# A change to a kernel

A Trainium2 kernel in raw Bass. Each change is traced through the code before it is run; then its result is given, and at the end why.

## The inputs

From the reference program:

~~~python
kernel_name = 'mk_dlrm_tower_d1_rec_r8_6da897'
~~~

The reference program's inputs, by name, type and shape:

~~~text
dense_ctx: float32 [2048, 16]
ids: int32 [2048, 39]
tbl_0: float32 [125000, 16]
tbl_1: float32 [125000, 16]
tbl_2: float32 [1250, 16]
tbl_3: float32 [125000, 16]
tbl_4: float32 [1000, 16]
tbl_5: float32 [1250, 16]
tbl_6: float32 [12500, 16]
tbl_7: float32 [1000, 16]
tbl_8: float32 [1000, 16]
tbl_9: float32 [125000, 16]
tbl_10: float32 [1250, 16]
tbl_11: float32 [1250, 16]
tbl_12: float32 [12500, 16]
tbl_13: float32 [1000, 16]
tbl_14: float32 [12500, 16]
tbl_15: float32 [1000, 16]
tbl_16: float32 [125000, 16]
tbl_17: float32 [125000, 16]
tbl_18: float32 [12500, 16]
tbl_19: float32 [12500, 16]
tbl_20: float32 [125000, 16]
tbl_21: float32 [1000, 16]
tbl_22: float32 [12500, 16]
tbl_23: float32 [12500, 16]
tbl_24: float32 [125000, 16]
tbl_25: float32 [12500, 16]
tbl_26: float32 [12500, 16]
tbl_27: float32 [12500, 16]
tbl_28: float32 [1250, 16]
tbl_29: float32 [12500, 16]
tbl_30: float32 [1000, 16]
tbl_31: float32 [1250, 16]
tbl_32: float32 [12500, 16]
tbl_33: float32 [1250, 16]
tbl_34: float32 [1000, 16]
tbl_35: float32 [12500, 16]
tbl_36: float32 [1000, 16]
tbl_37: float32 [1000, 16]
tbl_38: float32 [125000, 16]
W_top1: float32 [272, 512]
b_top1: float32 [512]
W_top2: float32 [512, 256]
b_top2: float32 [256]
W_top3: float32 [256, 1]
L0_rec_w0: float32 [39, 39, 128]
L0_rec_w1: float32 [39, 64, 128]
L0_rec_w2: float32 [39, 64, 128]
L0_rec_b0: float32 [128]
L0_rec_b1: float32 [128]
L0_rec_b2: float32 [128]
~~~

## The kernel

This version passes the check below.

~~~python
from contextlib import ExitStack
import concourse.bass as bass
from concourse import mybir
P = 128
B = 2048
F = 39
D = 16
S = 128
HALF = S // 2
BT = B // P
LANES = 4
Q = D // LANES
CHUNK = LANES * P
CHUNKS = BT * Q
ROT = 3
STACKED = 4
PARTS = ((32, 96, 0), (0, 32, 1), (96, 128, 1))
ROWS0 = ROT * F
ROTATIONS = list(range((F + 1) // 2))
T0 = -(-len(ROTATIONS) // ROT)
ROWS = F + ROT * T0
T1 = (F + 1) // 2
I0 = (T0 + 1) // 2
TILES0 = [tuple(range(2 * j, min(2 * j + 2, T0))) for j in range(I0)]
I1 = T1 // 2
PRODS = 8
HIS = 6
LOS = 4
SPREAD_PLACE = 6
TRANSPOSE_PLACE = 13
STACK_PLACE = 18
ROT_PLACE = 3
DIRECT1_PLACE = 2
RELU2_PLACE = 1
MAPS1_PLACE = 5
DIRECT0_PLACE = 5
GATHER_PLACE = 3
SUM_PLACE = 7
QUARTERS = [range(F * i // 4, F * (i + 1) // 4) for i in range(4)]
LAG = 3
H1 = 512
H2 = 256
DENSE = 16
BANDS = (0, 32, 64)
BANDED = 80
M1 = H1 // P
M2 = H2 // P
NB = 512
BLOCKS = B // NB
ALU = mybir.AluOpType
ACT = mybir.ActivationFunctionType
F32 = mybir.dt.float32
I32 = mybir.dt.int32
F32R = mybir.dt.float32r
WHOLE, V, G = "whole", "V", "G"
KINDS1 = [V, G, WHOLE, G, V, G, WHOLE, G, V, WHOLE]
KINDS2 = [V, G, WHOLE, G, V, WHOLE, G, G, V, G]
MID = "TT0T000"
HEAD2 = I1 - MID.count("T")
LAYER1 = [(1, j, kind) for j, kind in enumerate(KINDS1)]
LAYER0 = [(0, j, WHOLE) for j in range(I0)]
LAYER2 = [(2, j, kind) for j, kind in enumerate(KINDS2)]
HEAD, TAIL = LAYER2[:HEAD2], LAYER2[HEAD2:]
MIDDLE = [(TAIL if x == "T" else LAYER0)[MID[:i].count(x)] for i, x in enumerate(MID)]
ITEMS = LAYER1 + MIDDLE + HEAD
FIRST_ITEMS = LAYER1 + LAYER0 + HEAD
LAST_ITEMS = LAYER1 + TAIL + HEAD + TAIL
TWICE = len(TAIL)
def count(items, kinds):
    return sum(kind in kinds for _, _, kind in items)
NI = len(ITEMS)
NS = count(ITEMS, (V, G))
STORED = (WHOLE, G)
NP = count(ITEMS, STORED)
WHOLE1, WHOLE2 = ([j for _, j, kind in layer if kind == WHOLE] for layer in (LAYER1, LAYER2))
SPLIT1, SPLIT2 = ([j for _, j, kind in layer if kind != WHOLE] for layer in (LAYER1, LAYER2))
ALL = (WHOLE, V, G)
assert KINDS1[STACKED] != WHOLE and KINDS2[STACKED] != WHOLE
assert Q % 2 == 0 and NP * Q % PRODS == 0 and NS * Q % HIS == 0 and NS * Q % LOS == 0 and len(TAIL) == 3
assert 2 * H1 <= len(SPLIT1) * 2 * S and M1 * H2 <= len(SPLIT2) * 2 * S
def wait_past(eng, sem, value):
    if not isinstance(value, int) or value > 0:
        eng.wait_ge(sem, value)
def before(c, kinds=ALL):
    start = count(LAYER0, kinds)
    if isinstance(c, int) and c == 0:
        return start
    return start + count(FIRST_ITEMS, kinds) + count(ITEMS, kinds) * (c - 1)
def items_of(c):
    if isinstance(c, int):
        return LAYER0 if c < 0 else FIRST_ITEMS if c == 0 else LAST_ITEMS if c == CHUNKS - 1 else ITEMS
    return ITEMS
def upto(c, k, kinds=ALL):
    own = count(items_of(c)[:k + 1], kinds)
    return own if isinstance(c, int) and c < 0 else before(c, kinds) + own
def at(c, layer, j, late=False):
    where = [k for k, item in enumerate(items_of(c)) if item[:2] == (layer, j)]
    return where[-1 if late else 0]
def place(items, k):
    return k - len(TAIL) if items is FIRST_ITEMS else k
def back(c, k, n, kinds=ALL):
    while True:
        for i in range(k - 1, -1, -1):
            n -= items_of(c)[i][2] in kinds
            if n == 0:
                return c, i
        if isinstance(c, int) and c < 0:
            return None
        c, k = c - 1, len(items_of(c - 1))
def rows_of(j):
    first = 4 * j - (j > STACKED)
    if j == STACKED:
        return (first, first + 2), (first + 1, first + 2)
    return (first, first + 1), (first + 2, first + 3)
def dlrm_tower(nc, tables, ids, dense_t, ident, w0a, w0b, w1_whole, w2_whole, w_split, cin_bias, wt1, wt1d, bt1,
               wt2, bt2, wt3, x0rows, logits, out):
    with ExitStack() as ctx:
        def sb(name, shape, dt=F32):
            return ctx.enter_context(nc.sbuf_tensor(name, shape, dt))
        def ps(name, shape, dt=F32):
            return ctx.enter_context(nc.psum_tensor(name, shape, dt))
        def sem(name):
            return ctx.enter_context(nc.semaphore(name))
        ident_sb = sb("ident_sb", [P, P])
        w0_sb = sb("w0_sb", [P, T0, S])
        w1_sb = sb("w1_sb", [P, 2 * len(WHOLE1), S])
        w2_sb = sb("w2_sb", [P, 2 * len(WHOLE2), S])
        w_hi = sb("w_hi", [P, NS, 2, S], F32R)
        w_lo = sb("w_lo", [P, NS, 2, S], F32R)
        cb_sb = sb("cb_sb", [P, 3])
        wt3_sb = sb("wt3_sb", [P, M2])
        bt1_sb = sb("bt1_sb", [P, M1])
        bt2_sb = sb("bt2_sb", [P, M2])
        ids_sb = sb("ids_sb", [P, F], I32)
        emb = sb("emb", [P, F, D])
        emb_rot = sb("emb_rot", [P, D, ROWS0])
        x0stack = sb("x0stack", [ROWS0, CHUNK])
        x0rot = sb("x0rot", [P, T0, CHUNK])
        x0rep = sb("x0rep", [P, TWICE + I1, 2, CHUNK])
        prod = sb("prod", [P, PRODS, 2, CHUNK])
        hi = sb("hi", [P, HIS, 2, CHUNK], F32R)
        lo = sb("lo", [P, LOS, 2, CHUNK], F32R)
        direct = sb("direct", [P, 2, 2, CHUNK])
        lanesum = sb("lanesum", [P, 2, CHUNK // 2])
        logit = sb("logit", [P, 2, P])
        ps_v = ps("ps_v", [P, 2, CHUNK])
        maps1 = ps("maps1", [P, CHUNK])
        maps2 = ps("maps2", [P, CHUNK])
        ps_z0 = ps("ps_z0", [P, CHUNK])
        ps_z1 = ps("ps_z1", [P, CHUNK])
        ps_z2 = ps("ps_z2", [P, CHUNK])
        ps_x = ps("ps_x", [P, CHUNK])
        stage0 = prod[:, 0:2, :, :].rearrange("p a b n -> p (a b n)")[:, 0:2 * T0 * S] \
            .rearrange("p (a g m) -> p a g m", a=2, m=S)
        stage = x0rep[:, 0:5, :, :].rearrange("p a b n -> p (a b n)")[:, 0:NS * 2 * S] \
            .rearrange("p (k g m) -> p k g m", g=2, m=S)
        once = x0rep[:, I1 - TWICE:I1, :, :].rearrange("p a b n -> p (a b n)")
        dense_in = x0rot[0:BANDED, 2:6, :].rearrange("p a n -> p (a n)")
        wt1d_in = x0rot[0:BANDED, 6, :]
        dense_st = hi[0:BANDED, 0:2, :, :].rearrange("p a b n -> p (a b n)")
        wt1d_st = hi[0:BANDED, 2, 0, :]
        wt1_sb = once[:, 0:2 * H1].rearrange("p (k m) -> p k m", k=2)
        wt2_sb = x0rot[:, 0:2, :].rearrange("p a n -> p (a n)").rearrange("p (k m) -> p k m", k=M1)
        all_logits = x0rep[:, 3:I1 - TWICE, :, :].rearrange("p a b n -> p (a b n)") \
            .rearrange("p (k n) -> p k n", k=2)
        hidden = x0rep[:, 0:3, :, :].rearrange("p a b n -> p (a b) n")
        y_sb = direct[0:1, :, :, :].rearrange("p a b n -> p (a b n)")
        w1_hi, w1_lo = (w[:, 0:2 * H1 // (2 * S), :, :].rearrange("p k g m -> p (k g m)")
                        .rearrange("p (k m) -> p k m", k=2) for w in (w_hi, w_lo))
        w2_hi, w2_lo = (w[:, NS - M1 * H2 // (2 * S):, :, :].rearrange("p k g m -> p (k g m)")
                        .rearrange("p (k m) -> p k m", k=M1) for w in (w_hi, w_lo))
        logit_hi, logit_lo = hi[:, 3, :, :], lo[:, 0, :, :]
        hidden_hi = hi[:, 4:6, :, :].rearrange("p a b n -> p (a b) n")
        hidden_lo = lo[:, 2:4, :, :].rearrange("p a b n -> p (a b) n")
        ps_h1 = (ps_v[:, 0, :], ps_v[:, 1, :], maps1[:, :], maps2[:, :])
        s_ids = [sem(f"s_ids{i}") for i in range(4)]
        s_cin_w = sem("s_cin_w")
        s_mlp_c = sem("s_mlp_c")
        s_mlp_w = sem("s_mlp_w")
        s_dense = sem("s_dense")
        s_dense_hi = sem("s_dense_hi")
        s_dense_lo = sem("s_dense_lo")
        s_spill = sem("s_spill")
        s_reload = sem("s_reload")
        s_store = sem("s_store")
        s_rot_start = sem("s_rot_start")
        s_rot_next = sem("s_rot_next")
        s_rot = sem("s_rot")
        s_rep = [sem(f"s_rep{j}") for j in range(I1)]
        s_gather = [sem(f"s_gather{i}") for i in range(4)]
        s_w0 = sem("s_w0")
        s_whi = sem("s_whi")
        s_wlo = sem("s_wlo")
        s_spread = sem("s_spread")
        s_xt = sem("s_xt")
        s_stack = sem("s_stack")
        s_prod = sem("s_prod")
        s_hi = sem("s_hi")
        s_lov = sem("s_lov")
        s_log = sem("s_log")
        s_used = sem("s_used")
        s_maps1 = sem("s_maps1")
        s_maps2 = sem("s_maps2")
        s_direct0 = sem("s_direct0")
        s_direct1 = sem("s_direct1")
        s_direct2 = sem("s_direct2")
        s_add = sem("s_add")
        s_sum = sem("s_sum")
        s_h1 = sem("s_h1")
        s_h1r = sem("s_h1r")
        s_h1_lo = sem("s_h1_lo")
        s_mlp_hi = sem("s_mlp_hi")
        s_mlp_lo = sem("s_mlp_lo")
        s_logit_hi = sem("s_logit_hi")
        s_logit_lo = sem("s_logit_lo")
        s_h2 = sem("s_h2")
        s_h2r = sem("s_h2r")
        s_y = sem("s_y")
        s_yc = sem("s_yc")
        s_out = sem("s_out")
        CIN_LOADS = 7
        ADDS = 2 * Q
        block = ctx.enter_context(nc.Block())
        def pair(parity, j):
            return x0rep[:, j + (TWICE if parity and j >= HEAD2 else 0), :, :]
        def wait_lo(eng, c, k):
            kind = items_of(c)[k][2]
            eng.wait_ge(s_lov if kind == V else s_log, upto(c, k, (kind,)))
        def wait_split_free(eng, c, k, buffers):
            past = back(c, k, buffers, (V, G))
            if past:
                eng.wait_ge(s_used, upto(*past))
        def slot_of(q, c, k, kinds, buffers):
            own = count(items_of(c)[:k], kinds)
            if isinstance(c, int) and c < 0:
                return own
            return (before(c if isinstance(c, int) and c == 0 else Q + q, kinds) + own) % buffers
        def split_slot(q, c, k, buffers):
            return slot_of(q, c, k, (V, G), buffers)
        def product_of(q, c, k):
            if items_of(c)[k][2] == V:
                return ps_v[:, :, :]
            return prod[:, slot_of(q, c, k, STORED, PRODS), :, :]
        def make_lo(eng, op, c, q, k, done):
            eng.wait_ge(s_hi, upto(c, k, (V, G)))
            wait_split_free(eng, c, k, LOS)
            low, high = lo[:, split_slot(q, c, k, LOS), :, :], hi[:, split_slot(q, c, k, HIS), :, :]
            product = product_of(q, c, k)
            if items_of(c)[k][1] != STACKED:
                op(low, product, high.bitcast(F32), ALU.subtract).then_inc(done, 1)
                return
            op(low[:, 0, :], product[:, 0, :], high[:, 0, :].bitcast(F32), ALU.subtract)
            op(high[HALF:, 1, :], product[HALF:, 1, :], high[HALF:, 1, :].bitcast(F32), ALU.subtract) \
                .then_inc(done, 1)
        def store_rows(eng, n, parity):
            eng.wait_ge(s_stack, n + 1)
            eng.nop(nofuse=True)
            if not isinstance(n, int) or n > 1:
                eng.wait_ge(s_prod, upto(n - 2, I1 - 1))
                eng.nop(nofuse=True)
            for at_row, rows in ((0, F), (F, ROWS - F)):
                eng.dma_start(x0rows[parity, at_row:at_row + rows, :], x0stack[0:ROT * rows:ROT, :]) \
                    .then_inc(s_store, 16)
        def rotations(eng, n, parity):
            eng.wait_ge(s_store, 32 * (n + 1))
            eng.nop(nofuse=True)
            if not isinstance(n, int) or n > 0:
                c = n - 2
                eng.wait_ge(s_prod, upto(c, at(c, 0, I0 - 1)))
                eng.nop(nofuse=True)
            start = isinstance(n, int) and n == 0
            groups = ((0, T0, s_rot),)
            if start:
                groups = ((0, 2, s_rot_start), (2, 2, s_rot_next), (4, T0 - 4, s_rot))
            for first, tiles, landed in groups:
                rows = x0rows[parity, first:first + 1, :]
                rows = bass.AP(rows.tensor, rows.offset, [[CHUNK, F], [T0 * CHUNK, ROT], [1, tiles * CHUNK]])
                eng.dma_start(x0rot[0:ROWS0, first:first + tiles, :].rearrange("p a n -> p (a n)"),
                              rows).then_inc(landed, 16)
        @block.sync
        def _(sp):
            def replicate(n, parity):
                c = n - 1
                for j in list(range(HEAD2, I1)) + list(range(HEAD2)):
                    if (not isinstance(n, int) or n > 0) and (2, j) in [x[:2] for x in items_of(c)]:
                        sp.wait_ge(s_prod, upto(c, at(c, 2, j)))
                        sp.nop(nofuse=True)
                    for lower, upper, i in PARTS:
                        row, other = rows_of(j)[i]
                        rows = x0rows[parity, row:row + 1, :]
                        into = pair(parity, j)[lower:upper, :, :]
                        if other == row + 1:
                            rows = bass.AP(rows.tensor, rows.offset, [[0, upper - lower], [1, 2 * CHUNK]])
                            into = into.rearrange("p b n -> p (b n)")
                        else:
                            rows = bass.AP(rows.tensor, rows.offset, [[0, upper - lower], [(other - row) * CHUNK, 2],
                                                                      [1, CHUNK]])
                        sp.dma_start(into, rows).then_inc(s_rep[j], 16)
            def spill(t):
                sp.wait_ge(s_add, ADDS * (t + 1))
                sp.nop(nofuse=True)
                sp.dma_start(logits[:, :, bass.ds(P * t, P)], logit[:, :, :]).then_inc(s_spill, 16)
            def load_ids(t, i):
                first, fields = QUARTERS[i][0], len(QUARTERS[i])
                if not isinstance(t, int) or t > 0:
                    sp.wait_ge(s_gather[i], 16 * fields * t)
                    sp.nop(nofuse=True)
                sp.dma_start(ids_sb[:, first:first + fields],
                             ids[bass.ds(t, 1), :, first:first + fields].rearrange("o p f -> (o p) f")) \
                    .then_inc(s_ids[i], 16)
            def step(t, q):
                c = Q * t + q
                replicate(c + 1, (q + 1) % 2)
            for i in range(4):
                load_ids(0, i)
            for dst, src in ((stage, w_split.rearrange("p (k g) m -> p k g m", g=2)),
                             (stage0[:, 0, :, :], w0a), (stage0[:, 1, :, :], w0b),
                             (ident_sb[:, :], ident), (w1_sb[:, :, :], w1_whole),
                             (w2_sb[:, :, :], w2_whole), (cb_sb[:, :], cin_bias)):
                sp.dma_start(dst, src).then_inc(s_cin_w, 16)
            for dst, src in ((wt3_sb[:, :], wt3), (bt1_sb[:, :], bt1), (bt2_sb[:, :], bt2)):
                sp.dma_start(dst, src).then_inc(s_mlp_c, 16)
            for i in range(4):
                load_ids(1, i)
            sp.wait_ge(s_wlo, 1)
            store_rows(sp, 0, 0)
            rotations(sp, 0, 0)
            replicate(0, 0)
            store_rows(sp, 1, 1)
            rotations(sp, 1, 1)
            step(0, 0)
            load_ids(2, 0)
            load_ids(2, 1)
            step(0, 1)
            load_ids(2, 2)
            with sp.Fori(0, BT - 2) as t:
                step(t, 2)
                load_ids(t + 2, 3)
                step(t, 3)
                load_ids(t + 3, 0)
                step(t + 1, 0)
                load_ids(t + 3, 1)
                spill(t)
                step(t + 1, 1)
                load_ids(t + 3, 2)
            for q in range(2, Q):
                step(BT - 2, q)
            step(BT - 1, 0)
            spill(BT - 2)
            for q in range(1, Q - 1):
                step(BT - 1, q)
            end = CHUNKS - 1
            sp.wait_ge(s_prod, upto(end - 1, at(end - 1, 0, I0 - 1)))
            sp.dma_start(dense_in, dense_t).then_inc(s_dense, 16)
            sp.dma_start(wt1d_in, wt1d).then_inc(s_dense, 16)
            sp.dma_start(wt2_sb, wt2.rearrange("(k p) m -> p k m", p=P)).then_inc(s_mlp_w, 16)
            sp.wait_ge(s_prod, upto(end, at(end, 2, I1 - 1)))
            sp.dma_start(wt1_sb, wt1.rearrange("(k p) m -> p k m", p=P)).then_inc(s_mlp_w, 16)
            sp.wait_ge(s_spill, 16 * (BT - 1))
            sp.wait_ge(s_prod, upto(end, at(end, 2, HEAD2 - 1)))
            sp.dma_start(all_logits[:, :, 0:P * (BT - 1)], logits[:, :, 0:P * (BT - 1)]).then_inc(s_reload, 16)
            sp.wait_ge(s_yc, BLOCKS)
            sp.dma_start(out.rearrange("b o -> o b"), y_sb).then_inc(s_out, 16)
            sp.wait_ge(s_out, 16)
        @block.gpsimd
        def _(pool):
            def gather(i, fields):
                for f in fields:
                    pool.indirect_dma_start(
                        emb[:, f, :], None, tables[f][:, :],
                        bass.IndirectOffsetOnAxis(ap=ids_sb[:, f:f + 1], axis=0)).then_inc(s_gather[i], 16)
            def lane_sums(t, q):
                c, half = Q * t + q, CHUNK // 2
                r = direct[:, q % 2, :, :]
                pool.wait_ge(s_direct0, c + 1)
                pool.wait_ge(s_direct1, c + 1)
                pool.wait_ge(s_direct2, c + 1)
                done = ADDS * t + (2 * q - 1 if q else 0)
                wait_past(pool, s_add, done)
                if q == 0:
                    pool.tensor_tensor(lanesum[:, :, :], r[:, :, 0:half], r[:, :, half:], ALU.add) \
                        .then_inc(s_add, 1)
                    pool.wait_ge(s_add, done + 1)
                else:
                    pool.tensor_tensor(lanesum[:, :, :], lanesum[:, :, :], r[:, :, 0:half], ALU.add) \
                        .then_inc(s_add, 1)
                    pool.wait_ge(s_add, done + 1)
                    pool.tensor_tensor(lanesum[:, :, :], lanesum[:, :, :], r[:, :, half:], ALU.add) \
                        .then_inc(s_add, 1)
                    pool.wait_ge(s_add, done + 2)
                pool.sem_inc(s_sum, 1)
                if q == Q - 1:
                    last = isinstance(t, int) and t == BT - 1
                    if last:
                        pool.wait_ge(s_prod, upto(c, at(c, 2, HEAD2 - 1)))
                    else:
                        wait_past(pool, s_spill, 16 * t)
                    pool.tensor_tensor(all_logits[:, :, P * t:] if last else logit[:, :, :],
                                       lanesum[:, :, 0:P], lanesum[:, :, P:half], ALU.add).then_inc(s_add, 1)
            def step(t, q, tile=None, i=None):
                c = Q * t + q
                items = items_of(c)
                mine = [k for k, (_, _, kind) in enumerate(items) if kind == G]
                start, summed = GATHER_PLACE if q == 2 else 0, SUM_PLACE
                fields = list(QUARTERS[i]) if tile is not None else []
                for n, k in enumerate(mine):
                    if n == summed and (not isinstance(c, int) or c > 0):
                        lane_sums(*((t, q - 1) if q else (t - 1, Q - 1)))
                    if n == start and fields:
                        pool.wait_ge(s_ids[i], 16 * (tile + 1))
                        pool.nop(nofuse=True)
                        pool.wait_ge(s_spread, ROT * tile)
                        pool.nop(nofuse=True)
                    make_lo(pool, pool.tensor_tensor, c, q, k, s_log)
                    if n >= start and fields:
                        take = -(-len(fields) // (len(mine) - n))
                        gather(i, fields[:take])
                        fields = fields[take:]
                assert not fields
            for i in range(4):
                pool.wait_ge(s_ids[i], 16)
                gather(i, QUARTERS[i])
            pool.wait_ge(s_spread, ROT)
            for i in range(2):
                pool.wait_ge(s_ids[i], 32)
                gather(i, QUARTERS[i])
            step(0, 0, 1, 2)
            step(0, 1, 1, 3)
            with pool.Fori(0, BT - 2) as t:
                step(t, 2, t + 2, 0)
                step(t, 3, t + 2, 1)
                step(t + 1, 0, t + 2, 2)
                step(t + 1, 1, t + 2, 3)
            step(BT - 2, 2)
            step(BT - 2, 3)
            for q in range(Q - 1):
                step(BT - 1, q)
            step(BT - 1, Q - 1)
            lane_sums(BT - 1, Q - 1)
        @block.vector
        def _(dve):
            def wait_prod_free(c, k):
                if items_of(c)[k][2] == V:
                    past = back(c, k, 1, (V,))
                    if past:
                        wait_lo(dve, *past)
                    return
                past = back(c, k, PRODS, STORED)
                if past is None:
                    return
                if items_of(past[0])[past[1]][2] == WHOLE:
                    dve.wait_ge(s_used, upto(*past))
                else:
                    wait_lo(dve, *past)
            def twice(x):
                return x[:, None, :].broadcast_to([P, 2, CHUNK])
            def rotate(n, j, out):
                if j == 0:
                    dve.wait_ge(s_xt, n + 1)
                start = isinstance(n, int) and n == 0
                if start and j == 0:
                    dve.wait_ge(s_rot_start, 16)
                if start and j == 1:
                    dve.wait_ge(s_rot_next, 16)
                if j == (2 if start else 0):
                    dve.wait_ge(s_rot, 16 * (n + 1))
                tiles = len(TILES0[j])
                nc.vector.tensor_tensor(out[0:ROWS0, 0:tiles, :],
                                        ps_x[0:ROWS0, None, :].broadcast_to([ROWS0, tiles, CHUNK]),
                                        x0rot[0:ROWS0, 2 * j:2 * j + tiles, :], ALU.mult).then_inc(s_prod, 1)
            def product(c, q, k):
                layer, j, _ = items_of(c)[k]
                out = product_of(q, c, k)
                wait_prod_free(c, k)
                if layer == 0:
                    rotate(c + 1, j, out)
                    return
                chunk, parity, maps, made = c, q % 2, maps1, s_maps1
                if layer == 2:
                    maps, made = maps2, s_maps2
                    if j >= HEAD2 and k < at(c, 2, 0):
                        chunk, parity = c - 1, (q + 1) % 2
                if j == 0:
                    dve.wait_ge(made, 2 * (c + 1))
                dve.wait_ge(s_rep[j], 48 * (chunk + 1))
                nc.vector.tensor_tensor(out, pair(parity, j), twice(maps), ALU.mult) \
                    .then_inc(s_prod, 1)
            def step(t, q, late):
                c = Q * t + q
                items = items_of(c)
                for k, (layer, j, kind) in enumerate(items):
                    waits = items is LAST_ITEMS and (layer, j) == (2, 0)
                    while late and (late[0][3] <= k or waits or kind == V):
                        ago, q1, k1, _ = late.pop(0)
                        make_lo(dve, nc.vector.tensor_tensor, c - ago, q1, k1, s_lov)
                    product(c, q, k)
                    if kind == V:
                        late.append((0, q, k, k + LAG))
                return [(ago + 1, q1, k1, due - len(items)) for ago, q1, k1, due in late]
            dve.wait_ge(s_cin_w, 16 * CIN_LOADS)
            nc.vector.tensor_tensor(w0_sb[:, :, :], stage0[:, 0, :, :], stage0[:, 1, :, :], ALU.add) \
                .then_inc(s_w0, 1)
            dve.wait_ge(s_whi, 1)
            dve.wait_ge(s_gather[3], 16 * len(QUARTERS[3]))
            nc.vector.tensor_tensor(w_lo[:, :, :, :], stage, w_hi[:, :, :, :].bitcast(F32),
                                    ALU.subtract).then_inc(s_wlo, 1)
            dve.wait_ge(s_w0, 1)
            for j in range(I0):
                rotate(0, j, product_of(0, -1, j))
            late = []
            for q in range(Q):
                late = step(0, q, late)
            with dve.Fori(1, BT - 1) as t:
                for q in range(Q):
                    late = step(t, q, late)
            for q in range(Q):
                late = step(BT - 1, q, late)
            end = CHUNKS - 1
            for _, q, k, _ in late:
                make_lo(dve, nc.vector.tensor_tensor, end, q, k, s_lov)
            def subtract(dst, x, x_hi, done):
                nc.vector.tensor_tensor(dst, x, x_hi.bitcast(F32), ALU.subtract).then_inc(done, 1)
            dve.wait_ge(s_dense_hi, 2)
            low, last = slice(BANDS[1], BANDS[1] + DENSE), slice(BANDS[2], BANDS[2] + DENSE)
            subtract(dense_st[low, :], dense_in[low, :], dense_st[low, :], s_dense_lo)
            subtract(wt1d_st[last, :], wt1d_in[last, :], wt1d_st[last, :], s_dense_lo)
            dve.wait_ge(s_mlp_hi, 1)
            subtract(w1_lo, wt1_sb, w1_hi, s_mlp_lo)
            dve.wait_ge(s_mlp_hi, 2)
            subtract(w2_lo, wt2_sb, w2_hi, s_mlp_lo)
            def mlp(n):
                wait_past(dve, s_h2, M2 * n)
                for m in range(M1):
                    dve.wait_ge(s_h1r, 2 * (M1 * n + m + 1))
                    subtract(hidden_lo[:, m, :], hidden[:, m, :], hidden_hi[:, m, :], s_h1_lo)
                if not isinstance(n, int) or n < BLOCKS - 1:
                    dve.wait_ge(s_logit_hi, n + 1)
                    subtract(logit_lo, all_logits[:, :, bass.ds(NB * n + NB, NB)], logit_hi, s_logit_lo)
            mlp(0)
            with dve.Fori(1, BLOCKS - 1) as n:
                mlp(n)
            mlp(BLOCKS - 1)
        @block.scalar
        def _(act):
            def spread(t):
                for i in range(4):
                    act.wait_ge(s_gather[i], 16 * len(QUARTERS[i]) * (t + 1))
                wait_past(act, s_xt, Q * t)
                for i in range(ROT):
                    nc.scalar.activation(emb_rot[:, :, i:ROWS0:ROT].rearrange("p d f -> p f d"),
                                         emb[:, :, :], ACT.Copy).then_inc(s_spread, 1)
            def spread_first():
                for n, fields in enumerate(QUARTERS):
                    first, end = fields[0], fields[-1] + 1
                    act.wait_ge(s_gather[n], 16 * len(fields))
                    for i in range(ROT):
                        last = nc.scalar.activation(
                            emb_rot[:, :, ROT * first + i:ROT * end:ROT].rearrange("p d f -> p f d"),
                            emb[:, first:end, :], ACT.Copy)
                        if n == len(QUARTERS) - 1:
                            last.then_inc(s_spread, 1)
            def stack_copy(n):
                act.wait_ge(s_xt, n + 1)
                wait_past(act, s_store, 32 * n)
                nc.scalar.activation(x0stack[:, :], ps_x[0:ROWS0, :], ACT.Copy).then_inc(s_stack, 1)
            def relu_maps(z, layer, rows, maps, contracted, done):
                act.wait_ge(s_used, contracted)
                for half in (0, HALF):
                    nc.scalar.activation(maps[half:half + HALF, :], z[rows:rows + HALF, :], ACT.Relu,
                                         bias=cb_sb[rows:rows + HALF, layer:layer + 1]).then_inc(done, 1)
            def relu_direct(z, layer, rows, parity, done):
                nc.scalar.activation(direct[rows:rows + HALF, parity, 0, :], z[rows:rows + HALF, :], ACT.Relu,
                                     bias=cb_sb[rows:rows + HALF, layer:layer + 1]).then_inc(done, 1)
            def relu2(c, parity, contracted):
                act.wait_ge(s_used, contracted)
                nc.scalar.activation(direct[:, parity, 1, :], ps_z2[:, :], ACT.Relu,
                                     bias=cb_sb[:, 2:3]).then_inc(s_direct2, 1)
            def round_hi(c, q, k):
                act.wait_ge(s_prod, upto(c, k))
                wait_split_free(act, c, k, HIS)
                nc.scalar.activation(hi[:, split_slot(q, c, k, HIS), :, :], product_of(q, c, k),
                                     ACT.Copy).then_inc(s_hi, 1)
            def step(t, q):
                c = Q * t + q
                items = items_of(c)
                more, first = items is not LAST_ITEMS, items is FIRST_ITEMS
                ahead = more and items_of(c + 1) is not LAST_ITEMS
                head = at(c, 2, 0)
                for k, (layer, j, kind) in enumerate(items):
                    if k == head:
                        if not first:
                            act.wait_ge(s_prod, upto(c, at(c, 2, I1 - 1)))
                        relu_maps(ps_z1, 1, HALF, maps2, upto(c, I1 - 1), s_maps2)
                    if kind != WHOLE:
                        round_hi(c, q, k)
                    if k == SPREAD_PLACE and q == 2 and ahead:
                        spread(t + 1)
                    if k == place(items, STACK_PLACE) and ahead:
                        stack_copy(c + 2)
                        store_rows(act, c + 2, q % 2)
                    if k == ROT_PLACE and more and not first:
                        rotations(act, c + 1, (q + 1) % 2)
                    if k == head + DIRECT1_PLACE:
                        relu_direct(ps_z1, 1, 0, q % 2, s_direct1)
                    if k == head + RELU2_PLACE and not first:
                        relu2(c - 1, (q + 1) % 2, upto(c, at(c, 2, I1 - 1)))
                    if k == head + MAPS1_PLACE and more:
                        relu_maps(ps_z0, 0, 0, maps1, upto(c, at(c, 0, I0 - 1)), s_maps1)
                    if k == head + DIRECT0_PLACE and more:
                        wait_past(act, s_sum, c)
                        relu_direct(ps_z0, 0, HALF, (q + 1) % 2, s_direct0)
            act.wait_ge(s_cin_w, 16 * CIN_LOADS)
            nc.scalar.activation(w_hi[:, :, :, :], stage, ACT.Copy).then_inc(s_whi, 1)
            spread_first()
            stack_copy(0)
            relu_maps(ps_z0, 0, 0, maps1, I0, s_maps1)
            relu_direct(ps_z0, 0, HALF, 0, s_direct0)
            stack_copy(1)
            for q in range(Q):
                step(0, q)
            with act.Fori(1, BT - 1) as t:
                for q in range(Q):
                    step(t, q)
            for q in range(Q):
                step(BT - 1, q)
            end = CHUNKS - 1
            act.wait_ge(s_dense, 32)
            act.wait_ge(s_used, upto(end, max(k for k, item in enumerate(items_of(end)) if item[2] != WHOLE
                                              and split_slot(Q - 1, end, k, HIS) < 3)))
            nc.scalar.activation(dense_st, dense_in, ACT.Copy).then_inc(s_dense_hi, 1)
            nc.scalar.activation(wt1d_st, wt1d_in, ACT.Copy).then_inc(s_dense_hi, 1)
            act.wait_ge(s_mlp_w, 16 * 2)
            act.wait_ge(s_used, upto(end, I1 - 1))
            nc.scalar.activation(w1_hi, wt1_sb, ACT.Copy).then_inc(s_mlp_hi, 1)
            relu2(end, end % 2, upto(end, len(LAST_ITEMS) - 1))
            nc.scalar.activation(w2_hi, wt2_sb, ACT.Copy).then_inc(s_mlp_hi, 1)
            act.wait_ge(s_mlp_c, 16 * 3)
            def mlp(n):
                for m in range(M1):
                    act.wait_ge(s_h1, M1 * n + m + 1)
                    if m == 0:
                        wait_past(act, s_h2, M2 * n)
                    for h in (hidden, hidden_hi):
                        nc.scalar.activation(h[:, m, :], ps_h1[m], ACT.Relu,
                                             bias=bt1_sb[:, m:m + 1]).then_inc(s_h1r, 1)
                if not isinstance(n, int) or n < BLOCKS - 1:
                    if isinstance(n, int) and n == BLOCKS - 2:
                        act.wait_ge(s_add, ADDS * BT)
                    nc.scalar.activation(logit_hi, all_logits[:, :, bass.ds(NB * n + NB, NB)],
                                         ACT.Copy).then_inc(s_logit_hi, 1)
                for m, z in enumerate((ps_z0, ps_z1)):
                    act.wait_ge(s_h2, M2 * n + m + 1)
                    if m == 0:
                        wait_past(act, s_y, n)
                    nc.scalar.activation(hidden[:, M1 + m, :], z[:, :], ACT.Relu,
                                         bias=bt2_sb[:, m:m + 1]).then_inc(s_h2r, 1)
                act.wait_ge(s_y, n + 1)
                if isinstance(n, int) and n == 0:
                    act.wait_ge(s_sum, CHUNKS)
                nc.scalar.activation(y_sb[0:1, bass.ds(NB * n, NB)], ps_z2[0:1, :], ACT.Copy).then_inc(s_yc, 1)
            mlp(0)
            with act.Fori(1, BLOCKS - 2) as n:
                mlp(n)
            mlp(BLOCKS - 2)
            mlp(BLOCKS - 1)
        @block.tensor
        def _(pe):
            def transposes(n, q, rotated):
                wait_past(pe, s_stack, n)
                wait_past(pe, s_prod, rotated)
                for d in range(LANES):
                    last = nc.tensor.transpose(ps_x[0:ROWS0, P * d:P * (d + 1)],
                                               emb_rot[:, LANES * q + d, :], ident_sb[:, :])
                last.then_inc(s_xt, 1)
            def whole(item, x, w, tiles, z, first, final, counted, rows=P):
                pe.wait_ge(s_prod, item)
                for i, tile in enumerate(tiles):
                    last = nc.tensor.matmul(z[:, :], w[0:rows, tile, :], x[0:rows, i, :],
                                            start=first and i == 0, stop=final and i == len(tiles) - 1)
                if counted:
                    last.then_inc(s_used, 1)
            def low_passes(c, q, k, done):
                layer, j, _ = items_of(c)[k]
                z, row = (ps_z0, ps_z1, ps_z2)[layer], split_row(layer, j)
                lo_slot = split_slot(q, c, k, LOS)
                wait_lo(pe, c, k)
                passes = [(w_hi[:, row, 0, :], lo[:, lo_slot, 0, :]), (w_hi[:, row, 1, :], lo[:, lo_slot, 1, :])]
                if j == STACKED:
                    stack = hi[:, split_slot(q, c, k, HIS), 1, :]
                    passes[1:] = [(w_lo[:, row, 1, :], stack), (w_hi[:, row, 1, :], stack)]
                for i, (w, x) in enumerate(passes):
                    last = nc.tensor.matmul(z[:, :], w, x, start=False, stop=j == I1 - 1 and i == len(passes) - 1)
                last.then_inc(s_used, done)
            def split_row(layer, j):
                return SPLIT1.index(j) if layer == 1 else len(SPLIT1) + SPLIT2.index(j)
            def contract(c, q, k, counted=True):
                layer, j, kind = items_of(c)[k]
                x = None if kind == V else product_of(q, c, k)
                z = (ps_z0, ps_z1, ps_z2)[layer]
                if j == 0:
                    wait_past(pe, (s_direct0, s_direct1, s_direct2)[layer], c + 1 if layer == 0 else c)
                if layer == 0:
                    whole(upto(c, k), x, w0_sb, TILES0[j], z, j == 0, j == I0 - 1, counted, ROWS0)
                    return
                if kind == WHOLE:
                    w, wholes = (w1_sb, WHOLE1) if layer == 1 else (w2_sb, WHOLE2)
                    tile = 2 * wholes.index(j)
                    whole(upto(c, k), x, w, (tile, tile + 1), z, j == 0, j == I1 - 1, counted)
                    return
                hi_slot, row = split_slot(q, c, k, HIS), split_row(layer, j)
                pe.wait_ge(s_hi, upto(c, k, (V, G)))
                for i in range(1 if j == STACKED else 2):
                    for w in (w_lo, w_hi):
                        nc.tensor.matmul(z[:, :], w[:, row, i, :], hi[:, hi_slot, i, :],
                                         start=j == 0 and i == 0 and w is w_lo, stop=False)
            def step(t, q):
                c = Q * t + q
                items = items_of(c)
                ahead = items is not LAST_ITEMS and items_of(c + 1) is not LAST_ITEMS
                held = None
                for k, (layer, j, kind) in enumerate(items):
                    if k == place(items, TRANSPOSE_PLACE) and ahead:
                        if q == Q - 2:
                            pe.wait_ge(s_spread, ROT * (t + 2))
                        transposes(c + 2, (q + 2) % Q, upto(c, at(c, 0, I0 - 1)))
                    ends = j == (I0 if layer == 0 else I1) - 1 or k == len(items) - 1
                    if held is not None and ends and kind == WHOLE:
                        low_passes(c, q, held, 1)
                        held = None
                    contract(c, q, k, held is None)
                    if held is not None:
                        low_passes(c, q, held, 1 if kind != WHOLE else 2)
                        held = None
                    if kind != WHOLE:
                        held = k
                        if ends:
                            low_passes(c, q, k, 1)
                            held = None
            pe.wait_ge(s_cin_w, 16 * CIN_LOADS)
            pe.wait_ge(s_spread, ROT)
            transposes(0, 0, 0)
            pe.wait_ge(s_w0, 1)
            for k in range(I0):
                contract(-1, 0, k)
            transposes(1, 1, I0)
            pe.wait_ge(s_wlo, 1)
            for q in range(Q):
                step(0, q)
            with pe.Fori(1, BT - 1) as t:
                for q in range(Q):
                    step(t, q)
            for q in range(Q):
                step(BT - 1, q)
            pe.wait_ge(s_mlp_c, 16 * 3)
            pe.wait_ge(s_mlp_w, 16 * 2)
            pe.wait_ge(s_reload, 16)
            pe.wait_ge(s_dense_lo, 2)
            pe.wait_ge(s_direct0, CHUNKS)
            pe.wait_ge(s_direct1, CHUNKS)
            def three_passes(z, w_high, w_low, x_high, x_low, first, final):
                nc.tensor.matmul(z, w_low, x_high, start=first, stop=False)
                nc.tensor.matmul(z, w_high, x_high, start=False, stop=False)
                return nc.tensor.matmul(z, w_high, x_low, start=False, stop=final)
            def mlp(n):
                cols = bass.ds(NB * n, NB)
                wait_past(pe, s_h1r, 2 * M1 * n)
                start = isinstance(n, int) and n == 0
                if not start:
                    pe.wait_ge(s_logit_lo, n)
                for m in range(M1):
                    ms = slice(P * m, P * (m + 1))
                    for k in range(2):
                        if start:
                            nc.tensor.matmul(ps_h1[m], wt1_sb[:, k, ms], all_logits[:, k, cols], start=k == 0,
                                             stop=False)
                        else:
                            three_passes(ps_h1[m], w1_hi[:, k, ms], w1_lo[:, k, ms], logit_hi[:, k, :],
                                         logit_lo[:, k, :], k == 0, False)
                    nc.tensor.matmul(ps_h1[m], wt1d_st[:, ms], dense_st[:, cols], start=False, stop=True) \
                        .then_inc(s_h1, 1)
                wait_past(pe, s_h2r, M2 * n)
                if start:
                    pe.wait_ge(s_mlp_lo, 2)
                for k in range(M1):
                    pe.wait_ge(s_h1_lo, M1 * n + k + 1)
                    for m, z in enumerate((ps_z0, ps_z1)):
                        ms = slice(P * m, P * (m + 1))
                        last = three_passes(z[:, :], w2_hi[:, k, ms], w2_lo[:, k, ms], hidden_hi[:, k, :],
                                            hidden_lo[:, k, :], k == 0, k == M1 - 1)
                        if k == M1 - 1:
                            last.then_inc(s_h2, 1)
                wait_past(pe, s_yc, n)
                if isinstance(n, int) and n == 0:
                    pe.wait_ge(s_direct2, CHUNKS)
                for k in range(M2):
                    pe.wait_ge(s_h2r, M2 * n + k + 1)
                    last = nc.tensor.matmul(ps_z2[0:1, :], wt3_sb[:, k:k + 1], hidden[:, M1 + k, :],
                                            start=k == 0, stop=k == M2 - 1)
                last.then_inc(s_y, 1)
            mlp(0)
            with pe.Fori(1, BLOCKS) as n:
                mlp(n)
def kernel(**inputs):
    import numpy as np
    import concourse.bacc as bacc
    from concourse.bass_utils import run_bass_kernel_spmd as run
    f32 = np.float32
    x = {k: np.asarray(v) for k, v in inputs.items()}
    w0 = x["L0_rec_w0"]
    w0a, w0b = np.zeros((P, T0, S), f32), np.zeros((P, T0, S), f32)
    h = np.arange(F)
    for n, r in enumerate(ROTATIONS):
        i, t = divmod(n, T0)
        k = (h + r) % F
        w0a[ROT * h + i, t] = w0[h, k]
        if r:
            w0b[ROT * h + i, t] = w0[k, h]
    def pairs(w):
        half = np.concatenate([np.full(upper - lower, i) for lower, upper, i in sorted(PARTS)])
        row = np.array([[rows_of(j)[i][t] for i in half] for j in range(I1) for t in range(2)])
        return np.ascontiguousarray(w[row, np.arange(P) % HALF].transpose(1, 0, 2))
    swap = np.r_[HALF:S, 0:HALF]
    w1, w2 = pairs(x["L0_rec_w1"][:, :, swap]), pairs(x["L0_rec_w2"])
    def tiles(w, items):
        return np.ascontiguousarray(w[:, [2 * j + i for j in items for i in range(2)]])
    cin_bias = np.stack([x["L0_rec_b0"], x["L0_rec_b1"][swap], x["L0_rec_b2"]], axis=1)
    wt1 = x["W_top1"][np.r_[swap, S:S + S + DENSE]]
    dense_t, wt1d = np.zeros((BANDED, B), f32), np.zeros((BANDED, H1), f32)
    for band in BANDS:
        dense_t[band:band + DENSE], wt1d[band:band + DENSE] = x["dense_ctx"].T, wt1[2 * S:]
    arrays = {
        "ids": np.concatenate([x["ids"].reshape(BT, P, F), np.zeros((1, P, F), x["ids"].dtype)]),
        "dense_t": dense_t,
        "ident": np.eye(P, dtype=f32),
        "w0a": w0a,
        "w0b": w0b,
        "w1_whole": tiles(w1, WHOLE1),
        "w2_whole": tiles(w2, WHOLE2),
        "w_split": np.concatenate([tiles(w1, SPLIT1), tiles(w2, SPLIT2)], axis=1),
        "cin_bias": np.ascontiguousarray(cin_bias),
        "wt1": np.ascontiguousarray(wt1[:2 * S]),
        "wt1d": wt1d,
        "bt1": np.ascontiguousarray(x["b_top1"].reshape(M1, P).T),
        "wt2": x["W_top2"],
        "bt2": np.ascontiguousarray(x["b_top2"].reshape(M2, P).T),
        "wt3": np.ascontiguousarray(x["W_top3"].reshape(M2, P).T),
    }
    tables = {f"tbl_{f}": x[f"tbl_{f}"] for f in range(F)}
    nc = bacc.Bacc("TRN2", target_bir_lowering=False, num_devices=1)
    def dram(name, a):
        return nc.dram_tensor(name, a.shape, mybir.dt.from_np(a.dtype), kind="ExternalInput").ap()
    tbl_aps = [dram(f"tbl_{f}", tables[f"tbl_{f}"]) for f in range(F)]
    aps = {name: dram(name, a) for name, a in arrays.items()}
    out = nc.dram_tensor("out", (B, 1), F32, kind="ExternalOutput").ap()
    x0rows = nc.dram_tensor("x0rows", (2, ROWS, CHUNK), F32, kind="Internal").ap()
    logits = nc.dram_tensor("logits", (P, 2, P * (BT - 1)), F32, kind="Internal").ap()
    dlrm_tower(nc, tbl_aps, x0rows=x0rows, logits=logits, out=out, **aps)
    arrays.update(tables)
    r = run(nc, [arrays], core_ids=[0])
    return r.results[0]["out"]
~~~

## The check

Each version is built for the chip and then run in the instruction-level simulator with its race detector on. The run must end, and the outputs must be finite and agree with the reference within bounds. A version can fail by a data race, a semaphore race, a deadlock, NaN or inf, wrong values, a read of memory that it has not written, or a refusal by the build. The simulator fills memory that was never written with NaN and refuses most reads of bytes that still belong to an earlier tile.

## Change 1, to the kernel above

~~~diff
--- before.py
+++ after.py
@@ -281,9 +281,13 @@
         def _(sp):
             def replicate(n, parity):
                 c = n - 1
-                for j in list(range(HEAD2, I1)) + list(range(HEAD2)):
+                start = isinstance(n, int) and n == 0
+                for j in range(I1) if start else list(range(HEAD2, I1)) + list(range(HEAD2)):
                     if (not isinstance(n, int) or n > 0) and (2, j) in [x[:2] for x in items_of(c)]:
                         sp.wait_ge(s_prod, upto(c, at(c, 2, j)))
+                        sp.nop(nofuse=True)
+                    if isinstance(n, int) and n == 1 and j >= HEAD2:
+                        sp.wait_ge(s_prod, upto(c, at(c, 1, j)))
                         sp.nop(nofuse=True)
                     for lower, upper, i in PARTS:
                         row, other = rows_of(j)[i]
@@ -322,12 +326,12 @@
                 sp.dma_start(dst, src).then_inc(s_mlp_c, 16)
             for i in range(4):
                 load_ids(1, i)
-            sp.wait_ge(s_wlo, 1)
             store_rows(sp, 0, 0)
             rotations(sp, 0, 0)
+            sp.wait_ge(s_wlo, 1)
+            sp.wait_ge(s_rot, 16)
             replicate(0, 0)
-            store_rows(sp, 1, 1)
-            rotations(sp, 1, 1)
+            sp.wait_ge(s_store, 32 * 2)
             step(0, 0)
             load_ids(2, 0)
             load_ids(2, 1)
@@ -598,7 +602,7 @@
                     if k == place(items, STACK_PLACE) and ahead:
                         stack_copy(c + 2)
                         store_rows(act, c + 2, q % 2)
-                    if k == ROT_PLACE and more and not first:
+                    if k == ROT_PLACE and more:
                         rotations(act, c + 1, (q + 1) % 2)
                     if k == head + DIRECT1_PLACE:
                         relu_direct(ps_z1, 1, 0, q % 2, s_direct1)
@@ -616,6 +620,7 @@
             relu_maps(ps_z0, 0, 0, maps1, I0, s_maps1)
             relu_direct(ps_z0, 0, HALF, 0, s_direct0)
             stack_copy(1)
+            store_rows(act, 1, 1)
             for q in range(Q):
                 step(0, q)
             with act.Fori(1, BT - 1) as t:
~~~

### Trace

1. The diff in order.
 - `replicate`: for n = 0 the order of j becomes 0..9 instead of 7,8,9,0..6. It touches x0rep, `x0rows[0]` and `s_rep[j]`.
 - `replicate`: for n = 1 and j >= HEAD2, a new wait on `s_prod` of `at(c, 1, j)`, with a nop.
 - SP prologue: `s_wlo` wait moved after `store_rows(0)` and `rotations(0)`. A wait `s_rot >= 16` is added, `store_rows(1)` and `rotations(1)` go, and a wait `s_store >= 64` is added.
 - Scalar `step`: `not first` dropped, so chunk 0 also issues `rotations(act, 1, 1)` at k = 3 (x0rot, `x0rows[1]`, `s_rot`).
 - Scalar prologue: `store_rows(act, 1, 1)` after `stack_copy(1)` (x0stack, `x0rows[1]`, `s_store`).

2. Constants. ROTATIONS has 20 entries, so T0 = 7, ROWS = 60, I0 = 4, I1 = 10, HEAD2 = 7 and TWICE = 3. x0rep holds 13 pairs. FIRST_ITEMS has 10 + 4 + 7 = 21 items: layer 1 at k 0..9, layer 0 at 10..13, layer 2 head at 14..20. ITEMS has 24, with (2,7) at k 10, (2,8) at 11, (0,0) at 12. `before(0)` = 4.

3. Moved `s_wlo` wait. It protects `stage`, which is `x0rep[:, 0:5]`; NS = 7 + 8 = 15, so 15*2*128 = 3840 elements, in pairs 0..3. Do `store_rows(0)` or `rotations(0)` touch those bytes? They write `x0rows[0]` and `x0rot`, and read x0stack. `stage0` lies in prod. No alias. `replicate(0, 0)`, the first writer of x0rep after the load of `stage`, still follows the wait. `s_wlo` is incremented by the DVE subtract, which waited `s_whi`, so both readers of `stage` have finished.

4. Order of j in `replicate(0)`. Pairs 0..9 at parity 0; each j has its own semaphore with 3 DMAs, 48. Products wait `s_rep[j] >= 48`. No consumer counts on order across j. `x0rows[0]` was landed, since SP's `rotations` waited `s_store >= 32`. The waits on `s_wlo` and `s_rot` stand directly before a DMA without a nop; the tail code does the same with `s_spill` and `s_prod`, and a DMA's waits are carried out by the issuing sequencer before dispatch.

5. Store 1, now on the scalar queue. Two stores share `s_store`, and the Trainium skill's DMA page warns that in-flight DMAs on one semaphore can fill each other's counts. Can store 1's increments meet SP's wait for 32? `stack_copy(1)` first runs `wait_past(act, s_store, 32)`, and only then writes x0stack and bumps `s_stack` to 2. `store_rows(act, 1, 1)` waits `s_stack >= 2`. So store 1 starts after all 32 increments of store 0. Closed.
 For 64: the next store is store 2, issued in scalar step 0 at k = place(18) = 15. `stack_copy(2)` before it waits `s_store >= 64`. So 64 can only mean stores 0 and 1. That wait also protects x0stack against overwrite during store 1's read.

6. Who orders `replicate(1)` after store 1? SP's new `sp.wait_ge(s_store, 64)` directly before `step(0, 0)`. For `replicate(2)`, the first wait is `s_prod` of (2,7) at k 10 of chunk 1. In chunk 1 the scalar queue waits `s_store >= 96` in `rotations(act, 2, 0)` at k = 3 and later rounds k = 4 (a V item); DVE's `make_lo` for k = 4 needs that `s_hi` and comes no later than the product at k = 7 or 8. So k = 10 follows the landed store. This chain is unchanged.

7. `rotations(act, 1, 1)` in step 0. Waits: `s_store >= 64`, then n > 0 gives c = -1, `upto(-1, 3)` = 4, so `s_prod >= 4`. Does it overwrite x0rot while rotate(0) reads it? The four rotate(0) products are exactly `s_prod` 1..4, so no. `start` is false, so one group of 7 tiles bumps `s_rot` to 32. rotate(1) at k 10 waits `s_rot >= 16*2`. Could these increments meet waits for 16? DVE reached `s_prod` 4 only after `s_rot >= 16` at j = 2, so the first rotation had fully landed. SP's new wait for 16 can likewise only be met by the first rotation. Parity (0+1)%2 = 1 matches `x0rows[1]`.

8. Reuse of `x0rows`. Store 2 (parity 0) waits `upto(0, 9)` = 14: all layer-1 products of chunk 0, each after `s_rep[j] >= 48`; rotation 0 landed long before. Store 3 (parity 1) waits `upto(1, 9)`, which covers `s_rep[j] >= 96`, all of replicate(1)'s reads. Rotation 1's read finished before rotate(1), which is in `s_prod` 15..18 and before any chunk-1 product. Closed.

9. New wait in `replicate(1)`: j = 7, 8, 9 give thresholds 4+8 = 12, 13, 14. They write pairs 10..12, never used before. The wait means `s_rep[j]` was observed at 48 before the second batch adds to it. For j 0..6 the existing waits `upto(0, 14+j)` = 19..25 free pairs 0..6.

10. Could this deadlock? Startup chain: the gathers feed `spread_first`, PE transposes chunk 0, then `stack_copy(0)` bumps `s_stack` to 1. SP stores and rotates; DVE, having done `s_wlo`, runs rotate(0). PE contracts 4 items, `s_used` = 4, and scalar passes `relu_maps`. PE transposes chunk 1 after `s_stack >= 1` and `s_prod >= 4`; scalar runs `stack_copy(1)` and store 1; SP passes 64. Nothing here needs `replicate(0)` or SP beyond the rotations. SP issues `replicate(0)` before its wait for 64, so chunk 0 has its data. Products 12..14 need only `s_rep[7..9] >= 48` from `replicate(0)`, plus maps1 and freed slots. Their freeing needs scalar rounds past k = 3, where the rotation waits (64 and 4) do not depend on chunk-0 products. No product of chunk 0 needs `replicate(1)`; rotate(1) at k 10 needs the k = 3 rotation. No cycle.

11. Later trips. `isinstance(n, int) and n == 1` is false inside the Fori and for the last chunks, so these are unchanged. `more` still excludes LAST_ITEMS, so chunk 63 issues no rotation, and scalar rotations run n = 1..63, each once. Stores run 0 on SP and 1..63 on scalar, so `s_store` reaches 32(n+1) as before. The id loads follow `step(0, 0)` on SP; gathers of tile 1 need only loads issued earlier, so the delay blocks nothing. No operand changes engine legality: scalar already issues both kinds of DMA.

12. Weighing. The riskiest new access is `replicate(1)` reading `x0rows[1]`, now written by another queue; `sp.wait_ge(s_store, 32 * 2)` closes it, and the count cannot be met by other stores. The x0rot overwrite by rotation 1 is closed by `s_prod >= 4`. No fault remains, so the forecast is that the version passes.

Verdict before the run: it passes the check (chance of passing: 93 in 100).

### Result

The version passed the check.

## Why change 1 passed

A near version failed with a data race:

~~~text
RaceCondition: Single-core race (core 0)
READ(x0rows) without proper synchronization with prior op WRITE(x0rows) that updates s_store to 48, but this READ only waited on s_store >= 32. Both are SDMA packets (numbered per (queue, engine) ring, over the whole run, in the order their producers registered them): prior is packets on HWDGE queue of Activation (qActDynamicHW) engines 0,1,2,3,4,5,6,7,8,9,10,11,12 (#0 on engine 0); current is packets on HWDGE queue of SP (qSPDynamicHW) engines 0,1,2,3,4,5,6,7,8,9,10,11,12,13,14,15 (#53 on engine 0): different DMA queues, and nothing but a waited semaphore orders packets across queues. Remedy: [cut]
[cut]
~~~

From that version to this one:

~~~diff
--- before.py
+++ after.py
@@ -287,4 +287,7 @@
                         sp.wait_ge(s_prod, upto(c, at(c, 2, j)))
                         sp.nop(nofuse=True)
+                    if isinstance(n, int) and n == 1 and j >= HEAD2:
+                        sp.wait_ge(s_prod, upto(c, at(c, 1, j)))
+                        sp.nop(nofuse=True)
                     for lower, upper, i in PARTS:
                         row, other = rows_of(j)[i]
@@ -329,4 +332,5 @@
             sp.wait_ge(s_rot, 16)
             replicate(0, 0)
+            sp.wait_ge(s_store, 32 * 2)
             step(0, 0)
             load_ids(2, 0)
~~~

The risky place is `replicate(1)`, reading `x0rows[1]` from the SP queue. Before the change SP wrote those rows itself, and its `rotations(sp, 1, 1)` waited for `s_store` >= 64 before `step(0, 0)`. Now `store_rows(act, 1, 1)` writes them from the scalar queue, and both SP calls are gone.

In the near version SP's last `s_store` wait was 32, from `rotations(sp, 0, 0)`. Its message fits exactly: a write on the Activation queue that takes `s_store` to 48, the first DMA of store 1, against an SP read that waited only for 32. The message does not name the call, but it numbers the read #53 on engine 0 of the SP queue. Counting one packet per DMA from #0, 18 loads, 2 stores, 3 rotations and the 30 DMAs of `replicate(0)` come first, so #53 is the first DMA of `replicate(1)`.

The line `sp.wait_ge(s_store, 32 * 2)` restores the full count. No other store can supply it: store 1 starts after `stack_copy(1)` has seen 32, and store 2 after `stack_copy(2)` has seen 64.

The near version also lacked the `s_prod` waits 12, 13 and 14. They delay the second batch on `s_rep[7]` to `s_rep[9]` until the first 48 has been consumed. Each added wait alone is not run.

The deciding rule stands in the message, "nothing but a waited semaphore orders packets across queues", and the Trainium skill's DMA page agrees: the completion semaphore orders DMAs, and only the full increment means landed data.

On a chip. No chip run of this version is shown, and a pass in the simulator leaves that open.

The trace in hindsight. The forecast was right. Step 6 decided it: it tied `replicate(1)` to the new `s_store` wait of 64, while step 5 showed that only stores 0 and 1 can supply that count. Step 7 closed the x0rot overwrite with `s_prod` >= 4, and step 10 found no cycle. Recounted: 21 and 24 items, thresholds 12 to 14 and 19 to 25, store counts 32, 64 and 96, and 3840 staged elements all hold. The pass settles the ordering and deadlock doubts for the simulator only. No step rested on left-out lines.

To carry over. When a DRAM write moves to another engine's DMA queue, list the waits that leave with the removed calls, and check that each reader on the old queue still waits for the write's full semaphore count, itself or through a chain of other engines' waits, before its first read.
